# A change to a kernel

A Trainium2 kernel in Tile for eight cores. Each change is traced through the code before it is run; then its result is given, and at the end why.

## The inputs

From the reference program:

~~~python
kernel_name = 'mk_seq_postln_d1_jaxref_r4_906d6c'
~~~

The reference program's inputs, by name, type and shape, before any split over the cores:

~~~text
L0_attn_x: bfloat16 [8, 512, 256]
L0_attn_W_in: bfloat16 [256, 768]
L0_attn_b_in: bfloat16 [768]
L0_attn_short_w: bfloat16 [768, 3]
L0_attn_short_b: bfloat16 [768]
L0_attn_W1: bfloat16 [3, 64]
L0_attn_b1: bfloat16 [64]
L0_attn_f1: bfloat16 [64]
L0_attn_W2: bfloat16 [64, 64]
L0_attn_b2: bfloat16 [64]
L0_attn_f2: bfloat16 [64]
L0_attn_W3: bfloat16 [64, 256]
L0_attn_b3: bfloat16 [256]
L0_attn_filter_bias: bfloat16 [256]
L0_attn_W_out: bfloat16 [256, 256]
L0_attn_b_out: bfloat16 [256]
L0_ffn_gate_w: bfloat16 [16, 256]
L0_ffn_w1: bfloat16 [16, 128, 256]
L0_ffn_w3: bfloat16 [16, 128, 256]
L0_ffn_w2: bfloat16 [16, 256, 128]
L0_ffn_sw1: bfloat16 [128, 256]
L0_ffn_sw3: bfloat16 [128, 256]
L0_ffn_sw2: bfloat16 [256, 128]
~~~

## The kernel

This version passes the check below.

~~~python
import math
import ml_dtypes
import numpy as np
from concourse import mybir, bass
from concourse.libnrt import PhysicalAddress, get_dma_mask_from_physical, logical_to_physical_core_id
A = mybir.ActivationFunctionType
OP = mybir.AluOpType
F32, BF, F16, F32R = mybir.dt.float32, mybir.dt.bfloat16, mybir.dt.float16, mybir.dt.float32r
L, D, H = 512, 256, 128
RND = 12582912.0
TWO_PI = 6.283185
def input_shard_spec():
    s = ("core_a", "core_b", "hbm")
    return {
        "L0_attn_x": (s, None, None),
        "L0_ffn_w1": (s, None, None),
        "L0_ffn_w3": (s, None, None),
        "L0_ffn_w2": (s, None, None),
    }
def _consts():
    k = np.arange(256) + 0.5
    ang = 2 * np.pi * np.outer(np.arange(512), k) / 512
    f = np.concatenate([np.cos(ang), -np.sin(ang)], 1)
    part = lambda a: np.ascontiguousarray(a.reshape(-1, 128, a.shape[1]).transpose(1, 0, 2))
    fa = part(f[:256]).astype(np.float16)
    fb = part(-f[256:]).astype(np.float16)
    inv = part(f[:256].T).astype(np.float16)
    t = np.arange(L, dtype=np.float64) / (L - 1)
    i = np.arange(L, dtype=np.float64)
    ph = 1e-4 * 2 * np.pi * i / L
    pe = np.stack([t, np.cos(ph), -np.sin(ph), np.ones(L)])[:, ::-1] / (2 * np.pi)
    delta = np.abs(np.linspace(math.log(0.01) / 0.3, math.log(0.01) / 1.5, D))
    dec = np.exp(-t[:, None] * delta) * 2.0 ** (4 * (np.arange(L)[:, None] // 128))
    dec = part(dec).astype(np.float16)
    dout = part(np.exp(-delta[:, None] * (1 - t[None, :])) * 16.0).astype(np.float32)
    return dict(
        fa=fa, fb=fb, inv=inv, dec=dec, dout=dout,
        pe=np.ascontiguousarray(pe).astype(np.float32),
        i16=np.eye(128).astype(np.float16),
        ibf=np.eye(128).astype(ml_dtypes.bfloat16),
    )
def kernel(tc, ins, outs):
    nc = tc.nc
    V, S, G, T = nc.vector, nc.scalar, nc.gpsimd, nc.tensor
    I = {k.replace("L0_", ""): v for k, v in ins.items()}
    C = {k: nc.inline_tensor(v, name="c_" + k) for k, v in _consts().items()}
    with tc.tile_pool(name="sb", bufs=1) as sb, \
            tc.tile_pool(name="wk", bufs=3) as wk, \
            tc.tile_pool(name="dr", bufs=1, space=bass.MemoryType.DRAM) as dr, \
            tc.tile_pool(name="ps", bufs=1, space=bass.MemoryType.PSUM) as ps:
        def bank(dt=F32, tag="u", bufs=4):
            return ps.tile([128, 512 if dt in (F32, F32R) else 1024], dt, name="b_" + tag, tag=tag, bufs=bufs)
        fbank = lambda dt=F32: bank(dt, "f", 2)
        mbank = lambda dt=F32: bank(dt, "m", 2)
        mm = lambda out, l, r, st, sp: T.matmul(out, lhsT=l, rhs=r, start=st, stop=sp)
        p3 = lambda ap, n: ap.rearrange("p (a b) -> p a b", a=n)
        def load(eng, name, shape, src, dt=BF, dst=None):
            t_ = sb.tile(shape, dt, name=name)
            eng.dma_start(out=t_[:] if dst is None else dst(t_), in_=src)
            return t_
        def cload(eng, key, shape, dt):
            return load(eng, "k_" + key, shape, C[key][:], dt)
        xn = load(nc.sync, "xn", [128, 4, 256], I["attn_x"][0].rearrange("(n p) d -> p n d", p=128))
        ibf = cload(nc.scalar, "ibf", [128, 128], BF)
        f1b = load(nc.sync, "f1b", [4, 64], I["attn_f1"][:].unsqueeze(0).broadcast_to([4, 64]))
        w1a = load(nc.scalar, "w1a", [4, 64], I["attn_W1"][:], dst=lambda t_: t_[0:3, :])
        G.dma_start(out=w1a[3:4, :], in_=I["attn_b1"][:].unsqueeze(0))
        pe = cload(nc.sync, "pe", [4, 512], F32)
        wn = sb.tile([128, 2, 768], BF, name="wn")
        nc.scalar.dma_start(out=wn[:], in_=I["attn_W_in"][:].rearrange("(n p) w -> p n w", p=128))
        prm = sb.tile([6, 640], BF, name="prm")
        nc.sync.dma_start(out=prm[:, 0:384], in_=I["attn_short_w"][:].rearrange("(c p) k -> c (p k)", c=6))
        nc.scalar.dma_start(out=prm[:, 384:512], in_=I["attn_b_in"][:].rearrange("(c p) -> c p", c=6))
        G.dma_start(out=prm[:, 512:640], in_=I["attn_short_b"][:].rearrange("(c p) -> c p", c=6))
        w2a = load(nc.sync, "w2a", [65, 64], I["attn_W2"][:], dst=lambda t_: t_[0:64, :])
        G.dma_start(out=w2a[64:65, :], in_=I["attn_b2"][:].unsqueeze(0))
        sbz = sb.tile([128, 512], BF, name="sbz")
        junk = sb.tile([128, 512], BF, name="junk")
        V.memset(junk[:], 0.0)
        V.memset(sbz[:], 0.0)
        G.dma_start(out=sbz[0:1, :], in_=I["attn_short_b"][256:768].unsqueeze(0))
        prm2 = sb.tile([2, 256], BF, name="prm2")
        G.dma_start(out=prm2[:, 0:128], in_=I["attn_filter_bias"][:].rearrange("(n p) -> n p", n=2))
        G.dma_start(out=prm2[:, 128:256], in_=I["attn_b_out"][:].rearrange("(n p) -> n p", n=2))
        warm = sb.tile([128, 2], F32, name="warm")
        V.memset(warm[:], 0.0)
        S.activation(warm[:, 1:2], warm[:, 0:1], A.Silu)
        f2b = load(nc.scalar, "f2b", [65, 64], I["attn_f2"][:].unsqueeze(0).broadcast_to([65, 64]))
        dec = cload(nc.sync, "dec", [128, 4, 256], F16)
        i16 = cload(nc.sync, "i16", [128, 128], F16)
        fa = cload(nc.scalar, "fa", [128, 2, 512], F16)
        e1 = load(nc.sync, "e1", [128, 2, 256], I["ffn_w1"][:].rearrange("e h d -> h e d"))
        e3 = load(nc.sync, "e3", [128, 2, 256], I["ffn_w3"][:].rearrange("e h d -> h e d"))
        e2 = load(nc.sync, "e2", [128, 2, 2, 128], I["ffn_w2"][:].rearrange("e (n p) h -> p e n h", p=128))
        w3a = load(G, "w3a", [65, 256], I["attn_W3"][:], F16, dst=lambda t_: t_[0:64, :])
        G.dma_start(out=w3a[64:65, :], in_=I["attn_b3"][:].unsqueeze(0))
        inv = cload(nc.sync, "inv", [128, 4, 256], F16)
        wo_b = load(nc.sync, "wo_b", [128, 2, 256], I["attn_W_out"][:].rearrange("(n p) w -> p n w", p=128))
        dout = cload(nc.sync, "dout", [128, 2, 512], F32)
        fb = cload(nc.sync, "fb", [128, 2, 512], F16)
        gw = load(nc.sync, "gw", [16, 256], I["ffn_gate_w"][:])
        s1 = load(nc.sync, "s1", [128, 256], I["ffn_sw1"][:])
        s3 = load(nc.sync, "s3", [128, 256], I["ffn_sw3"][:])
        s2 = load(nc.sync, "s2", [128, 2, 128], I["ffn_sw2"][:].rearrange("(n p) h -> p n h", p=128))
        ones = sb.tile([128, 128], BF, name="ones")
        V.memset(ones[:], 1.0)
        negh = sb.tile([128, 2], F32, name="negh")
        V.memset(negh[:], -0.5)
        epst = sb.tile([128, 1], F32, name="epst")
        V.memset(epst[:], 1e-5)
        rnd = sb.tile([128, 1], F32, name="rnd")
        V.memset(rnd[:], RND)
        xT = sb.tile([128, 2, 512], F16, name="xT")
        h1a = sb.tile([65, 512], F32, name="h1a")
        V.memset(h1a[64:65, :], 1.0)
        uT = sb.tile([128, 6, 514], F16, name="uT")
        V.memset(uT[:, :, 0:2], 0.0)
        xTb = sb.tile([128, 2, 512], F16, name="xTb")
        h2 = sb.tile([128, 4, 65], F16, name="h2")
        V.memset(h2[:, :, 64:65], 1.0)
        land = sb.tile([128, 8, 4, 256], BF, name="land")
        for n in range(4):
            (V if n < 3 else G).memset(land[:, :, n, :], 0.0)
        def xpose(kc, copy):
            b = mbank(BF)
            for n in range(4):
                T.transpose(b[:, n * 128:n * 128 + 128], xn[:, n, kc * 128:kc * 128 + 128], ibf[:])
            copy(xT[:, kc, :], b[:, 0:512])
        par = sb.tile([128, 34], F32, name="par")
        parh = sb.tile([128, 18], F16, name="parh")
        dg = sb.tile([128, 6, 3, 128], F16, name="dg")
        def params():
            b = mbank(BF)
            for j in range(5):
                src = prm[:, j:384:3] if j < 3 else prm[:, 128 * j:128 * j + 128]
                T.transpose(b[:, 6 * j:6 * j + 6], src, ibf[0:6, 0:6])
            V.tensor_copy(parh[:], b[:, 0:18])
            V.tensor_copy(par[:, 0:30], b[:, 0:30])
        def params2_mm():
            b = fbank(BF)
            for j in range(2):
                T.transpose(b[:, 2 * j:2 * j + 2], prm2[:, 128 * j:128 * j + 128], ibf[0:2, 0:2])
            return b
        P_ = lambda j, c: par[:, 6 * j + c:6 * j + c + 1]
        fbias = par[:, 30:32]
        def diag(c0, eng):
            w = parh[:].rearrange("p (k c) -> p c k", k=3)[:, c0:c0 + 2, :]
            for c in range(2):
                eng.tensor_tensor(dg[:, c0 + c], ibf[:].unsqueeze(1).broadcast_to([128, 3, 128]),
                                  w[:, c, :].unsqueeze(2).broadcast_to([128, 3, 128]), OP.mult)
        def in_mm(c):
            b = bank()
            for kc in range(2):
                mm(b[:], wn[:, kc, 128 * c:128 * c + 128], xT[:, kc, :], kc == 0, kc == 1)
            return b
        def in_ev(c, b, eng):
            if eng is S:
                S.activation(uT[:, c, 2:514], b[:], A.Identity, bias=P_(3, c))
            else:
                V.tensor_scalar(uT[:, c, 2:514], b[:], P_(3, c), None, OP.add)
        red = {}
        def turns_tmp(key, src, np_, w):
            red[key] = wk.tile([np_, w], F32, name="tmp", tag="tmp")
            S.activation(red[key][:], src, A.Identity, bias=rnd[0:np_, :])
        def turns_sub(key, src, np_, w):
            n_ = sb.tile([np_, w], F32, name=key)
            V.scalar_tensor_tensor(n_[:], red[key][:], -RND, src, OP.add, OP.subtract)
            return n_
        w1f = sb.tile([4, 64], F32, name="w1f")
        w2f = sb.tile([65, 64], F32, name="w2f")
        K = [sb.tile([128, 1024], F16, name=f"K{i}") for i in range(2)]
        fh = [sb.tile([65, 512], F16, name=f"fh{i}") for i in range(2)]
        def keep_warm(b, n):
            for _ in range(n):
                mm(b[:], junk[:, 0:128], junk[:], True, True)
        def filt2_mm():
            b = fbank()
            for n in range(4):
                mm(b[:, 64 * n:64 * n + 64], h1a[:, 128 * n:128 * n + 128], w2f[:], True, True)
            return b
        def fh_mm(blk):
            b = fbank()
            if blk == 0:
                lst = [(0, fa, 0), (1, fa, 1)]
            else:
                lst = [(2, fa, 0), (3, fa, 1), (0, fb, 0), (1, fb, 1)]
            for j, (hc, f, c) in enumerate(lst):
                mm(b[0:65, :], h2[:, hc, :], f[:, c, :], j == 0, j == len(lst) - 1)
            return b
        def k_mm(blk, half):
            b = fbank()
            for j in range(2):
                c = half * 2 + j
                mm(b[:, 256 * j:256 * j + 256], fh[blk][:, 128 * c:128 * c + 128], w3a[:], True, True)
            return b
        def k_evac(blk, half, b, eng):
            dst = K[blk][:, 512 * half:512 * half + 512]
            if eng is S:
                S.activation(dst, b[:], A.Copy, scale=2.0 ** -6)
            else:
                V.tensor_scalar(dst, b[:], 2.0 ** -6, None, OP.mult)
        vm = sb.tile([128, 4, 256], F16, name="vm")
        def conv_mm(n):
            b = bank()
            mm(b[:], ones[:], sbz[:], True, False)
            for c in range(4):
                for k in range(3):
                    mm(b[:, 128 * c:128 * c + 128], uT[:, 2 + c, 128 * n + k:128 * n + k + 128], dg[:, 2 + c, k, :], False, (c, k) == (3, 2))
            return b
        x1d = [sb.tile([128, 256], F16, name=f"x1d{n}") for n in range(4)]
        def conv_x1(n, b):
            V.tensor_tensor(x1d[n][:], b[:, 0:256], dec[:, n, :], OP.mult)
        def conv_vm(n, b):
            V.scalar_tensor_tensor(vm[:, n, :], b[:, 256:512], 2.0 ** (-4 - 4 * n), x1d[n][:], OP.mult, OP.mult)
        Vf = [sb.tile([128, 1024], F16, name=f"V{i}") for i in range(2)]
        def v_mm(blk, half):
            b = bank()
            for j in range(2):
                c = half * 2 + j
                for tcn in range(2):
                    mm(b[:, 256 * j:256 * j + 256], fa[:, tcn, 128 * c:128 * c + 128], vm[:, 2 * blk + tcn, :], tcn == 0, tcn == 1)
            return b
        def v_ev(blk, half, b):
            S.activation(Vf[blk][:, 512 * half:512 * half + 512], b[:], A.Copy, scale=0.25)
        x0 = sb.tile([128, 2, 512], F32, name="x0")
        def x0_tap(c, k, eng):
            t_ = wk.tile([128, 512], F16, name=f"xt{k}")
            eng.tensor_scalar(t_[:], uT[:, c, k:k + 512], P_(k, c), P_(4, c) if k == 2 else 0.0, OP.mult, OP.add)
            return t_
        def x0_sum(c, ts, eng):
            eng.tensor_tensor(ts[0][:], ts[0][:], ts[1][:], OP.add)
            eng.tensor_tensor(x0[:, c, :], ts[0][:], ts[2][:], OP.add)
        def tr_mm(a1, a3, a2):
            b = mbank(BF)
            for n in range(2):
                T.transpose(b[:, 128 * n:128 * n + 128], a1(n), ibf[:])
                T.transpose(b[:, 256 + 128 * n:384 + 128 * n], a3(n), ibf[:])
                T.transpose(b[:, 512 + 128 * n:640 + 128 * n], a2(n), ibf[:])
            return b
        def tr_mm2(a1, a3, a2):
            b = tr_mm(a1, a3, a2)
            for kc in range(2):
                T.transpose(b[:, 768 + 16 * kc:784 + 16 * kc], gw[:, 128 * kc:128 * kc + 128], ibf[0:16, 0:16])
            return b
        mine = sb.tile([128, 2, 768], BF, name="mine")
        big = [sb.tile([128, 8, 768], BF, name=f"big{l}") for l in range(2)]
        shw = sb.tile([128, 768], BF, name="shw")
        gT = sb.tile([128, 2, 16], F16, name="gT")
        x2 = sb.tile([128, 4, 256], F16, name="x2")
        x2T = sb.tile([128, 2, 512], F16, name="x2T")
        cT = dr.tile([2, 16, 256], BF, name="cTd")
        cbc = sb.tile([128, 2, 16, 256], BF, name="cbc")
        m1 = sb.tile([128, 4, 1024], F16, name="m1")
        m0 = sb.tile([128, 2, 1024], F16, name="m0")
        P = [sb.tile([128, 1024], F16, name=f"P{i}") for i in range(3)]
        def cmul(eng, dst1, dst2, v, k):
            eng.tensor_tensor(dst1, v[:], k[:], OP.mult)
            eng.tensor_tensor(p3(dst2, 2), p3(v[:], 2), p3(k[:], 2)[:, ::-1, :], OP.mult)
        def csum(eng, dst, a, c):
            eng.tensor_tensor(dst[:, 0:512], a[:, 0:512], a[:, 512:1024], OP.subtract)
            eng.tensor_tensor(dst[:, 512:1024], c[:, 0:512], c[:, 512:1024], OP.add)
        class LN:
            def __init__(self, src, dst):
                self.src, self.dst = src, dst
            def stats(self):
                st = wk.tile([128, 6], F32, name="st")
                V.bn_stats(st[:], self.src)
                self.mv = wk.tile([128, 2], F32, name="mv")
                V.bn_aggr(self.mv[:], st[:])
                ve = wk.tile([128, 1], F32, name="ve")
                V.tensor_scalar(ve[:], self.mv[:, 1:2], 1e-5, None, OP.add)
                self.rs = wk.tile([128, 1], F32, name="rs")
                G.tensor_tensor(self.rs[:], ve[:], negh[:, 0:1], OP.pow)
            def norm(self):
                V.tensor_scalar(self.dst, self.src, self.mv[:, 0:1], self.rs[:], OP.subtract, OP.mult)
            def norm_act(self):
                nm = wk.tile([128, 1], F32, name="nm")
                G.tensor_scalar(nm[:], self.mv[:, 0:1], -1.0, 0.0, OP.mult, OP.add)
                G.tensor_tensor(nm[:], nm[:], self.rs[:], OP.mult)
                S.activation(self.dst, self.src, A.Identity, bias=nm[:], scale=self.rs[:])
            def stats_act(self):
                st = wk.tile([128, 6], F32, name="st")
                V.bn_stats(st[:], self.src)
                self.mv = wk.tile([128, 2], F32, name="mv")
                V.bn_aggr(self.mv[:], st[:])
                self.rs = wk.tile([128, 1], F32, name="rs")
                sd = wk.tile([128, 1], F32, name="sd")
                S.activation(sd[:], self.mv[:, 1:2], A.Sqrt, bias=epst[:])
                V.reciprocal(self.rs[:], sd[:])
        y = [sb.tile([128, 2, 256], F32R, name=f"y{i}") for i in range(2)]
        def inv_mm(ps_, h):
            b = fbank()
            n = 4 * len(ps_)
            for i in range(n):
                c4 = i % 4
                mm(b[:, 0:256], ps_[i // 4][:, 256 * c4 + 128 * h:256 * c4 + 128 * h + 128], inv[:, c4, :], i == 0, i == n - 1)
            return b
        def y_ev(blk, bs):
            tb = slice(256 * blk, 256 * blk + 256)
            ts = [wk.tile([128, 256], F32, name=f"t1{h}") for h in range(2)]
            for h in range(2):
                V.tensor_tensor(ts[h][:], bs[h][:, 0:256], dout[:, h, tb], OP.mult)
            for h in range(2):
                V.scalar_tensor_tensor(y[blk][:, h, :], ts[h][:], fbias[:, h:h + 1], x0[:, h, tb], OP.add, OP.mult)
        def res_mm(n):
            b = mbank()
            for kc in range(2):
                mm(b[:, 128 * kc:128 * kc + 128], xTb[:, kc, 128 * n:128 * n + 128], i16[:], kc == 0, False)
            return b
        def out_mm(n, h, b):
            blk, j = n // 2, n % 2
            mm(b[:, 0:256], y[blk][:, h, 128 * j:128 * j + 128], wo[:, h, :], False, h == 1)
        def x2t(n):
            bt = bank(F16)
            for kc in range(2):
                T.transpose(bt[:, 128 * kc:128 * kc + 128], x2[:, n, 128 * kc:128 * kc + 128], i16[:])
            return bt
        def x2t_ev(n, bt):
            S.copy(x2T[:, :, 128 * n:128 * n + 128], p3(bt[:, 0:256], 2))
        bc = lambda ap: ap.broadcast_to([128, 2, 16])
        class Gate:
            def __init__(self, blk):
                self.blk = blk
            def logits(self):
                self.b = mbank()
                for j in range(2):
                    n = 2 * self.blk + j
                    for kc in range(2):
                        mm(self.b[:, 16 * j:16 * j + 16], x2T[:, kc, 128 * n:128 * n + 128], gT[:, kc, :], kc == 0, kc == 1)
            def top(self):
                l3 = p3(self.b[:, 0:32], 2)
                top = wk.tile([128, 2, 8], F32, name="top")
                for j in range(2):
                    V.max(top[:, j, :], self.b[:, 16 * j:16 * j + 16])
                self.th = wk.tile([128, 2, 16], F32, name="th")
                V.tensor_tensor(self.th[:], l3, bc(top[:, :, 0:1]), OP.subtract)
                S.activation(self.th[:], self.th[:], A.Tanh, scale=0.5)
                self.mk = wk.tile([128, 2, 16], F32, name="mk")
                V.tensor_tensor(self.mk[:], l3, bc(top[:, :, 3:4]), OP.is_ge)
            def weights(self):
                th, mk = self.th, self.mk
                den = wk.tile([128, 2, 16], F32, name="den")
                sm = wk.tile([128, 2, 1], F32, name="sm")
                self.cw = wk.tile([128, 2, 16], BF, name="cw")
                return [
                    lambda: (V.tensor_scalar(den[:], th[:], -1.0, 1.0, OP.mult, OP.add),
                             V.scalar_tensor_tensor(th[:], th[:], 1.0, mk[:], OP.add, OP.mult),
                             V.reciprocal(den[:], den[:])),
                    lambda: V.tensor_tensor(th[:], th[:], den[:], OP.mult),
                    lambda: V.tensor_reduce(sm[:], th[:], mybir.AxisListType.X, OP.add),
                    lambda: V.reciprocal(sm[:], sm[:]),
                    lambda: V.tensor_tensor(self.cw[:], th[:], bc(sm[:]), OP.mult),
                ]
            def spread(self):
                bt = mbank(BF)
                for j in range(2):
                    T.transpose(bt[0:16, 128 * j:128 * j + 128], self.cw[:, j, :], ibf[:])
                cs = wk.tile([16, 256], BF, name="cs")
                S.copy(cs[:], bt[0:16, 0:256])
                nc.sync.dma_start(out=cT[self.blk], in_=cs[:])
                for l in range(2):
                    es = slice(8 * l, 8 * l + 8)
                    nc.sync.dma_start(out=cbc[:, self.blk, es], in_=cT[self.blk, es].unsqueeze(0).broadcast_to([128, 8, 256]))
        act = sb.tile([128, 2, 17, 256], BF, name="act")
        def up(blk, u):
            ba, bb = bank(), bank()
            units = [shw[:]] if u == 0 else [big[(u - 1) // 4][:, 2 * ((u - 1) % 4) + i, :] for i in range(2)]
            lo = 16 if u == 0 else 2 * (u - 1)
            n = len(units)
            dst = act[:, blk, lo:lo + n, :]
            xs = slice(256 * blk, 256 * blk + 256)
            for (bk, off) in ((ba, 0), (bb, 256)):
                for i, w in enumerate(units):
                    for kc in range(2):
                        mm(bk[:, 256 * i:256 * i + 256], w[:, off + 128 * kc:off + 128 * kc + 128], x2T[:, kc, xs], kc == 0, kc == 1)
            sl = wk.tile([128, 512], BF, name="sl")
            S.activation(sl[:, 0:256 * n], ba[:, 0:256 * n], A.Silu)
            V.tensor_tensor(dst, p3(sl[:, 0:256 * n], n), p3(bb[:, 0:256 * n], n), OP.mult)
        def cmb(blk, u, eng):
            lo = 2 * (u - 1)
            dst = act[:, blk, lo:lo + 2, :]
            eng.tensor_tensor(dst, dst, cbc[:, blk, lo:lo + 2, :], OP.mult)
        fin = sb.tile([128, 4, 256], BF, name="fin")
        def down(n):
            blk, j = n // 2, n % 2
            b = fbank()
            r = b[:, 0:256]
            for kc in range(2):
                mm(b[:, 128 * kc:128 * kc + 128], x2T[:, kc, 128 * n:128 * n + 128], i16[:], kc == 0, False)
            for i in range(17):
                e = (16, *range(16))[i]
                w = shw[:, 512:768] if e == 16 else big[e // 8][:, e % 8, 512:768]
                mm(r, act[:, blk, e, 128 * j:128 * j + 128], w, False, i == 16)
            return LN(r, fin[:, n, :])
        def send(n0, n1):
            with tc.collective(replica_groups=[list(range(8))], shared_outs=[land[:, :, n0:n1]], sems=1, alternate_barrier_sems=True) as cc:
                (r,) = cc.sems
                for arm in tc.SwitchCoreId([mybir.EngineType.Pool], n=256):
                    rank = arm.logical % 8
                    phys = lambda k: logical_to_physical_core_id(arm.logical - rank + k, arm.node_id_4, trn_type="TRN2")
                    pd = phys(0)
                    if rank != 0:
                        pa = PhysicalAddress.from_phys(pd)
                        m = get_dma_mask_from_physical(arm.pa.phys % 128, pd % 128)
                        cc.remote_dma(land[:, rank, n0:n1], fin[:, n0:n1], remote_sem=r, pid=pa.pnc, routing_id=pa.rid, dma_engine_mask=m)
                    else:
                        tot = sum(bin(get_dma_mask_from_physical(phys(k) % 128, pd % 128)).count("1") for k in range(1, 8))
                        cc.wait_entry_barrier(synchronizes=[land[:, :, n0:n1]])
                        cc.wait_inc(r, tot, acquire=[land[:, :, n0:n1]])
            o = outs[0][:].rearrange("b (n p) d -> p b n d", p=128)
            nc.sync.dma_start(out=o[:, 0, n0:n1], in_=fin[:, n0:n1])
            for n in range(n0, n1):
                nc.sync.dma_start(out=o[:, 1:5, n], in_=land[:, 1:5, n])
                (nc.scalar if n == 3 else nc.sync).dma_start(out=o[:, 5:8, n], in_=land[:, 5:8, n])
        ET = mybir.EngineType
        order = tc.manual_schedule(engines={ET.PE, ET.Activation, ET.DVE, ET.Pool})
        order.__enter__()
        keep_warm(fbank(), 8)
        V.tensor_tensor(w1f[:], w1a[:], f1b[:], OP.mult)
        xpose(0, V.tensor_copy)
        xpose(1, S.copy)
        b1 = fbank()
        mm(b1[0:64, :], w1f[:], pe[:], True, True)
        params()
        turns_tmp("n1", b1[0:64, :], 64, 512)
        bu = {2: in_mm(2)}
        n1 = turns_sub("n1", b1[0:64, :], 64, 512)
        in_ev(2, bu[2], S)
        for c in (3, 4, 5):
            bu[c] = in_mm(c)
        S.activation(h1a[0:64, :], n1[:], A.Sin, scale=-TWO_PI)
        V.scalar_tensor_tensor(w2f[:], w2a[:], 1.0 / (2 * math.pi), f2b[:], OP.mult, OP.mult)
        in_ev(3, bu[3], V)
        diag(2, V)
        in_ev(4, bu[4], S)
        in_ev(5, bu[5], S)
        diag(4, G)
        wo = sb.tile([128, 2, 256], F32R, name="wo")
        G.tensor_copy(wo[:], wo_b[:])
        bu[0] = in_mm(0)
        b2 = filt2_mm()
        turns_tmp("n2", b2[:, 0:256], 128, 256)
        cv = [conv_mm(0)]
        in_ev(0, bu[0], S)
        n2 = turns_sub("n2", b2[:, 0:256], 128, 256)
        ts0 = [x0_tap(0, k, G) for k in range(3)]
        x0_sum(0, ts0, G)
        S.activation(h2[:, :, 0:64], p3(n2[:], 4), A.Sin, scale=-TWO_PI)
        cv.append(conv_mm(1))
        conv_x1(0, cv[0])
        conv_vm(0, cv[0])
        bf0 = fh_mm(0)
        bu[1] = in_mm(1)
        conv_x1(1, cv[1])
        conv_vm(1, cv[1])
        S.copy(fh[0][:], bf0[0:65, :])
        in_ev(1, bu[1], S)
        bt = [tr_mm(lambda n: e1[:, 0, 128 * n:128 * n + 128], lambda n: e3[:, 0, 128 * n:128 * n + 128], lambda n: e2[:, 0, n, :])]
        V.tensor_copy(mine[:, 0, :], bt[0][:, 0:768])
        bv = [v_mm(0, 0)]
        bk = [k_mm(0, 0), k_mm(0, 1)]
        bv.append(v_mm(0, 1))
        v_ev(0, 0, bv[0])
        ts1 = [x0_tap(1, k, V) for k in range(2)]
        k_evac(0, 1, bk[1], V)
        k_evac(0, 0, bk[0], S)
        v_ev(0, 1, bv[1])
        ts1.append(x0_tap(1, 2, V))
        x0_sum(1, ts1, G)
        bf1 = fh_mm(1)
        bt.append(tr_mm(lambda n: e1[:, 1, 128 * n:128 * n + 128], lambda n: e3[:, 1, 128 * n:128 * n + 128], lambda n: e2[:, 1, n, :]))
        bp = params2_mm()
        cv = {2: conv_mm(2)}
        S.copy(fh[1][:], bf1[0:65, :])
        S.copy(mine[:, 1, :], bt[1][:, 0:768])
        gather = tc.collective(replica_groups=[list(range(8))], shared_outs=[big[0][:], big[1][:]], sems=2)
        cc = gather.__enter__()
        incs = [cc.remote_dma_broadcast_einops(big[l][:], mine[:, l, :], remote_sem=cc.sems[l], repeat="R p f -> S p R f")
                for l in range(2)]
        cmul(V, m0[:, 0, :], m0[:, 1, :], Vf[0], K[0])
        csum(V, P[0], m0[:, 0, :], m0[:, 1, :])
        V.tensor_copy(par[:, 30:34], bp[:, 0:4])
        conv_x1(2, cv[2])
        ib = [inv_mm(P[0:1], 0), inv_mm(P[0:1], 1)]
        for kc in range(2):
            S.activation(xTb[:, kc, :], xT[:, kc, :], A.Identity, bias=par[:, 32 + kc:33 + kc])
        y_ev(0, ib)
        conv_vm(2, cv[2])
        bt = tr_mm2(lambda n: s1[:, 128 * n:128 * n + 128], lambda n: s3[:, 128 * n:128 * n + 128], lambda n: s2[:, n, :])
        bk = [k_mm(1, 0), k_mm(1, 1)]
        cv[3] = conv_mm(3)
        k_evac(1, 0, bk[0], S)
        k_evac(1, 1, bk[1], S)
        S.copy(shw[:], bt[:, 0:768])
        for kc in range(2):
            S.copy(gT[:, kc, :].rearrange("p (l r) -> p l r", l=2), bt[:, 768 + 16 * kc:784 + 16 * kc].rearrange("p (r l) -> p l r", l=2))
        rb = [res_mm(0), res_mm(1)]
        for h in range(2):
            for j in range(2):
                out_mm(j, h, rb[j])
        conv_x1(3, cv[3])
        ln = [LN(rb[j][:, 0:256], x2[:, j, :]) for j in range(2)]
        ln[0].stats()
        conv_vm(3, cv[3])
        ln[1].stats()
        bv = [v_mm(1, 0), v_mm(1, 1)]
        v_ev(1, 0, bv[0])
        v_ev(1, 1, bv[1])
        G.tensor_tensor(m1[:, 2, :], Vf[1][:], K[0][:], OP.mult)
        ln[0].norm()
        ln[1].norm()
        bx = [x2t(0), x2t(1)]
        x2t_ev(0, bx[0])
        x2t_ev(1, bx[1])
        cmul(V, m1[:, 0, :], m1[:, 1, :], Vf[0], K[1])
        V.tensor_tensor(p3(m1[:, 3, :], 2), p3(Vf[1][:], 2), p3(K[0][:], 2)[:, ::-1, :], OP.mult)
        ga = Gate(0)
        ga.logits()
        up(0, 0)
        ga.top()
        cc.wait_inc(cc.sems[0], incs[0], acquire=[big[0][:]])
        V.tensor_tensor(m1[:, 0:2, :], m1[:, 0:2, :], m1[:, 2:4, :], OP.add)
        gw_ = ga.weights()
        up(0, 1)
        gw_[0]()
        csum(V, P[1], m1[:, 0, :], m1[:, 1, :])
        gw_[1]()
        ib = [inv_mm(P[1:2], 0), inv_mm(P[1:2], 1)]
        up(0, 2)
        gw_[2]()
        y_ev(1, ib)
        gw_[3]()
        up(0, 3)
        gw_[4]()
        rb = [res_mm(2), res_mm(3)]
        for h in range(2):
            for j in range(2):
                out_mm(2 + j, h, rb[j])
        cc.wait_inc(cc.sems[1], incs[1], acquire=[big[1][:]])
        gather.__exit__(None, None, None)
        up(0, 4)
        ln = [LN(rb[j][:, 0:256], x2[:, 2 + j, :]) for j in range(2)]
        ln[0].stats()
        ln[1].stats()
        up(0, 5)
        ln[0].norm_act()
        ln[1].norm_act()
        ga.spread()
        up(0, 6)
        up(0, 7)
        bx = [x2t(2), x2t(3)]
        x2t_ev(2, bx[0])
        x2t_ev(3, bx[1])
        up(0, 8)
        gb = Gate(1)
        gb.logits()
        gb.top()
        gw_ = gb.weights()
        up(1, 0)
        gw_[0]()
        for u in (2, 4, 6, 8):
            cmb(0, u, G)
        cmb(0, 1, V)
        gw_[1]()
        up(1, 1)
        gw_[2]()
        cmb(0, 3, V)
        gw_[3]()
        up(1, 2)
        gw_[4]()
        cmb(0, 5, V)
        up(1, 3)
        gb.spread()
        cmb(0, 7, V)
        up(1, 4)
        l0 = down(0)
        l0.stats()
        up(1, 5)
        l0.norm_act()
        for u in (2, 4):
            cmb(1, u, G)
        up(1, 6)
        cmb(1, 1, V)
        cmb(1, 3, V)
        l1 = down(1)
        cmb(1, 5, V)
        cmb(1, 6, V)
        l1.stats()
        up(1, 7)
        l1.norm_act()
        up(1, 8)
        cmb(1, 7, V)
        cmb(1, 8, V)
        S.activation(warm[:, 1:2], warm[:, 0:1], A.Sqrt)
        l2 = down(2)
        l2.stats_act()
        l2.norm()
        l3 = down(3)
        l3.stats_act()
        l3.norm()
        order.__exit__(None, None, None)
        send(0, 2)
        send(2, 3)
        send(3, 4)
~~~

## The check

Each version is built for the chip and then run in the instruction-level simulator with its race detector on. The run must end, and the outputs must be finite and agree with the reference within bounds. A version can fail by a data race, a semaphore race, a deadlock, NaN or inf, wrong values, a read of memory that it has not written, or a refusal by the build. The simulator fills memory that was never written with NaN and refuses most reads of bytes that still belong to an earlier tile. Tile gives a tile its slot at its first write; tiles of one tag take their slots in the order in which the code first writes them, while other ready work may be reordered; a deadlock over slots is found when the kernel is built. The race detector takes semaphore waits and drains, with what follows from them, as order. Queue order serves between TensorE's matmuls and transposes, except in the row-tile case below; on another engine it does not order a compute instruction's write after an earlier compute instruction's read, whatever the distance. It also counts as data races, when nothing orders them, two engines on one PSUM bank and 32-partition quadrant, reads included; two matmuls from different row tiles of one tiling mode into one bank and quadrant; and two Pool instructions in which different Q7 cores both read or both write the same 16 partitions, the cores being counted from each operand's start partition. A wait on an engine's compute instruction covers its earlier compute instructions. Most reads of SBUF or PSUM bytes last written under another tensor's name are refused, padding included.

## Change 1, to the kernel above

~~~diff
--- before.py
+++ after.py
@@ -60,12 +60,18 @@
             return t_
         def cload(eng, key, shape, dt):
             return load(eng, "k_" + key, shape, C[key][:], dt)
+        junk = sb.tile([128, 512], BF, name="junk")
+        V.memset(junk[:], 0.0)
         xn = load(nc.sync, "xn", [128, 4, 256], I["attn_x"][0].rearrange("(n p) d -> p n d", p=128))
         ibf = cload(nc.scalar, "ibf", [128, 128], BF)
+        pe = sb.tile([128, 512], F32, name="pe")
+        V.memset(pe[:], 0.0)
+        w1f = sb.tile([128, 64], F32, name="w1f")
+        V.memset(w1f[:], 0.0)
         f1b = load(nc.sync, "f1b", [4, 64], I["attn_f1"][:].unsqueeze(0).broadcast_to([4, 64]))
         w1a = load(nc.scalar, "w1a", [4, 64], I["attn_W1"][:], dst=lambda t_: t_[0:3, :])
         G.dma_start(out=w1a[3:4, :], in_=I["attn_b1"][:].unsqueeze(0))
-        pe = cload(nc.sync, "pe", [4, 512], F32)
+        nc.sync.dma_start(out=pe[0:4, :], in_=C["pe"][:])
         wn = sb.tile([128, 2, 768], BF, name="wn")
         nc.scalar.dma_start(out=wn[:], in_=I["attn_W_in"][:].rearrange("(n p) w -> p n w", p=128))
         prm = sb.tile([6, 640], BF, name="prm")
@@ -75,8 +81,6 @@
         w2a = load(nc.sync, "w2a", [65, 64], I["attn_W2"][:], dst=lambda t_: t_[0:64, :])
         G.dma_start(out=w2a[64:65, :], in_=I["attn_b2"][:].unsqueeze(0))
         sbz = sb.tile([128, 512], BF, name="sbz")
-        junk = sb.tile([128, 512], BF, name="junk")
-        V.memset(junk[:], 0.0)
         V.memset(sbz[:], 0.0)
         G.dma_start(out=sbz[0:1, :], in_=I["attn_short_b"][256:768].unsqueeze(0))
         prm2 = sb.tile([2, 256], BF, name="prm2")
@@ -104,8 +108,6 @@
         s2 = load(nc.sync, "s2", [128, 2, 128], I["ffn_sw2"][:].rearrange("(n p) h -> p n h", p=128))
         ones = sb.tile([128, 128], BF, name="ones")
         V.memset(ones[:], 1.0)
-        negh = sb.tile([128, 2], F32, name="negh")
-        V.memset(negh[:], -0.5)
         epst = sb.tile([128, 1], F32, name="epst")
         V.memset(epst[:], 1e-5)
         rnd = sb.tile([128, 1], F32, name="rnd")
@@ -119,8 +121,10 @@
         h2 = sb.tile([128, 4, 65], F16, name="h2")
         V.memset(h2[:, :, 64:65], 1.0)
         land = sb.tile([128, 8, 4, 256], BF, name="land")
-        for n in range(4):
-            (V if n < 3 else G).memset(land[:, :, n, :], 0.0)
+        V.memset(land[:, :, 0, :], 0.0)
+        V.tensor_tensor(w1f[0:4, :], w1a[:], f1b[:], OP.mult)
+        G.memset(land[:, :, 2, :], 0.0)
+        G.memset(land[:, :, 3, :], 0.0)
         def xpose(kc, copy):
             b = mbank(BF)
             for n in range(4):
@@ -166,7 +170,6 @@
             n_ = sb.tile([np_, w], F32, name=key)
             V.scalar_tensor_tensor(n_[:], red[key][:], -RND, src, OP.add, OP.subtract)
             return n_
-        w1f = sb.tile([4, 64], F32, name="w1f")
         w2f = sb.tile([65, 64], F32, name="w2f")
         K = [sb.tile([128, 1024], F16, name=f"K{i}") for i in range(2)]
         fh = [sb.tile([65, 512], F16, name=f"fh{i}") for i in range(2)]
@@ -188,7 +191,7 @@
                 mm(b[0:65, :], h2[:, hc, :], f[:, c, :], j == 0, j == len(lst) - 1)
             return b
         def k_mm(blk, half):
-            b = fbank()
+            b = bank() if blk else fbank()
             for j in range(2):
                 c = half * 2 + j
                 mm(b[:, 256 * j:256 * j + 256], fh[blk][:, 128 * c:128 * c + 128], w3a[:], True, True)
@@ -200,10 +203,11 @@
             else:
                 V.tensor_scalar(dst, b[:], 2.0 ** -6, None, OP.mult)
         vm = sb.tile([128, 4, 256], F16, name="vm")
-        def conv_mm(n):
-            b = bank()
-            mm(b[:], ones[:], sbz[:], True, False)
-            for c in range(4):
+        def conv_mm(n, part=None, b=None):
+            if part != 1:
+                b = bank()
+                mm(b[:], ones[:], sbz[:], True, False)
+            for c in (range(4) if part is None else (0, 1) if part == 0 else (2, 3)):
                 for k in range(3):
                     mm(b[:, 128 * c:128 * c + 128], uT[:, 2 + c, 128 * n + k:128 * n + k + 128], dg[:, 2 + c, k, :], False, (c, k) == (3, 2))
             return b
@@ -222,23 +226,29 @@
             return b
         def v_ev(blk, half, b):
             S.activation(Vf[blk][:, 512 * half:512 * half + 512], b[:], A.Copy, scale=0.25)
-        x0 = sb.tile([128, 2, 512], F32, name="x0")
+        x0 = sb.tile([128, 2, 512], F32R, name="x0")
+        dx0 = sb.tile([128, 2, 512], F32, name="dx0")
         def x0_tap(c, k, eng):
             t_ = wk.tile([128, 512], F16, name=f"xt{k}")
             eng.tensor_scalar(t_[:], uT[:, c, k:k + 512], P_(k, c), P_(4, c) if k == 2 else 0.0, OP.mult, OP.add)
             return t_
-        def x0_sum(c, ts, eng):
+        def x0_add(ts, eng):
             eng.tensor_tensor(ts[0][:], ts[0][:], ts[1][:], OP.add)
-            eng.tensor_tensor(x0[:, c, :], ts[0][:], ts[2][:], OP.add)
-        def tr_mm(a1, a3, a2):
-            b = mbank(BF)
+        def x0_fin(c, blk, ts):
+            tb = slice(256 * blk, 256 * blk + 256)
+            G.tensor_tensor(x0[:, c, tb], ts[0][:, tb], ts[2][:, tb], OP.add)
+        def x0_dec(c, blk):
+            tb = slice(256 * blk, 256 * blk + 256)
+            G.tensor_tensor(dx0[:, c, tb], x0[:, c, tb], dout[:, c, tb], OP.mult)
+        def tr_mm(a1, a3, a2, b=None):
+            b = mbank(BF) if b is None else b
             for n in range(2):
                 T.transpose(b[:, 128 * n:128 * n + 128], a1(n), ibf[:])
                 T.transpose(b[:, 256 + 128 * n:384 + 128 * n], a3(n), ibf[:])
                 T.transpose(b[:, 512 + 128 * n:640 + 128 * n], a2(n), ibf[:])
             return b
         def tr_mm2(a1, a3, a2):
-            b = tr_mm(a1, a3, a2)
+            b = tr_mm(a1, a3, a2, bank(BF))
             for kc in range(2):
                 T.transpose(b[:, 768 + 16 * kc:784 + 16 * kc], gw[:, 128 * kc:128 * kc + 128], ibf[0:16, 0:16])
             return b
@@ -253,12 +263,21 @@
         m1 = sb.tile([128, 4, 1024], F16, name="m1")
         m0 = sb.tile([128, 2, 1024], F16, name="m0")
         P = [sb.tile([128, 1024], F16, name=f"P{i}") for i in range(3)]
+        q4 = lambda ap: ap.rearrange("p (a b c) -> p a b c", a=2, b=2)
+        def hsl(h):
+            return slice(128 * h, 128 * h + 128)
+        def mul_re(eng, dst, v, k, h):
+            eng.tensor_tensor(p3(dst, 4)[:, :, hsl(h)], p3(v[:], 4)[:, :, hsl(h)], p3(k[:], 4)[:, :, hsl(h)], OP.mult)
+        def mul_im(eng, dst, v, k, h):
+            for r in range(2):
+                eng.tensor_tensor(q4(dst)[:, r, :, hsl(h)], q4(v[:])[:, r, :, hsl(h)], q4(k[:])[:, 1 - r, :, hsl(h)], OP.mult)
         def cmul(eng, dst1, dst2, v, k):
             eng.tensor_tensor(dst1, v[:], k[:], OP.mult)
             eng.tensor_tensor(p3(dst2, 2), p3(v[:], 2), p3(k[:], 2)[:, ::-1, :], OP.mult)
-        def csum(eng, dst, a, c):
-            eng.tensor_tensor(dst[:, 0:512], a[:, 0:512], a[:, 512:1024], OP.subtract)
-            eng.tensor_tensor(dst[:, 512:1024], c[:, 0:512], c[:, 512:1024], OP.add)
+        def csum(eng, dst, a, c, h=None):
+            cut = (lambda t_, r: t_[:, 512 * r:512 * r + 512]) if h is None else (lambda t_, r: q4(t_)[:, r, :, hsl(h)])
+            eng.tensor_tensor(cut(dst, 0), cut(a, 0), cut(a, 1), OP.subtract)
+            eng.tensor_tensor(cut(dst, 1), cut(c, 0), cut(c, 1), OP.add)
         class LN:
             def __init__(self, src, dst):
                 self.src, self.dst = src, dst
@@ -267,10 +286,8 @@
                 V.bn_stats(st[:], self.src)
                 self.mv = wk.tile([128, 2], F32, name="mv")
                 V.bn_aggr(self.mv[:], st[:])
-                ve = wk.tile([128, 1], F32, name="ve")
-                V.tensor_scalar(ve[:], self.mv[:, 1:2], 1e-5, None, OP.add)
                 self.rs = wk.tile([128, 1], F32, name="rs")
-                G.tensor_tensor(self.rs[:], ve[:], negh[:, 0:1], OP.pow)
+                G.tensor_scalar(self.rs[:], self.mv[:, 1:2], 1e-5, -0.5, OP.add, OP.pow)
             def norm(self):
                 V.tensor_scalar(self.dst, self.src, self.mv[:, 0:1], self.rs[:], OP.subtract, OP.mult)
             def norm_act(self):
@@ -295,23 +312,34 @@
                 c4 = i % 4
                 mm(b[:, 0:256], ps_[i // 4][:, 256 * c4 + 128 * h:256 * c4 + 128 * h + 128], inv[:, c4, :], i == 0, i == n - 1)
             return b
-        def y_ev(blk, bs):
-            tb = slice(256 * blk, 256 * blk + 256)
-            ts = [wk.tile([128, 256], F32, name=f"t1{h}") for h in range(2)]
-            for h in range(2):
-                V.tensor_tensor(ts[h][:], bs[h][:, 0:256], dout[:, h, tb], OP.mult)
-            for h in range(2):
-                V.scalar_tensor_tensor(y[blk][:, h, :], ts[h][:], fbias[:, h:h + 1], x0[:, h, tb], OP.add, OP.mult)
+        def y_ev(blk, h, b):
+            V.tensor_tensor(y[blk][:, h, :], b[:, 0:256], dx0[:, h, 256 * blk:256 * blk + 256], OP.mult)
         def res_mm(n):
             b = mbank()
+            for h in range(2):
+                mm(b[:, 0:256], x0[:, h, 128 * n:128 * n + 128], wo2[:, h, :], h == 0, False)
             for kc in range(2):
-                mm(b[:, 128 * kc:128 * kc + 128], xTb[:, kc, 128 * n:128 * n + 128], i16[:], kc == 0, False)
+                mm(b[:, 128 * kc:128 * kc + 128], xTb[:, kc, 128 * n:128 * n + 128], i16[:], False, False)
             return b
         def out_mm(n, h, b):
             blk, j = n // 2, n % 2
             mm(b[:, 0:256], y[blk][:, h, 128 * j:128 * j + 128], wo[:, h, :], False, h == 1)
+        class LNPair:
+            def __init__(self, srcs, dsts):
+                self.srcs, self.dsts = srcs, dsts
+                self.mv = wk.tile([128, 2, 2], F32, name="mvp")
+                self.rs = wk.tile([128, 2], F32, name="rsp")
+            def stats(self):
+                st = [wk.tile([128, 6], F32, name=f"stp{j}") for j in range(2)]
+                for j in range(2):
+                    V.bn_stats(st[j][:], self.srcs[j])
+                for j in range(2):
+                    V.bn_aggr(self.mv[:, j, :], st[j][:])
+                G.tensor_scalar(self.rs[:], self.mv[:, :, 1], 1e-5, -0.5, OP.add, OP.pow)
+            def norm(self, j):
+                V.tensor_scalar(self.dsts[j], self.srcs[j], self.mv[:, j, 0:1], self.rs[:, j:j + 1], OP.subtract, OP.mult)
         def x2t(n):
-            bt = bank(F16)
+            bt = fbank(F16)
             for kc in range(2):
                 T.transpose(bt[:, 128 * kc:128 * kc + 128], x2[:, n, 128 * kc:128 * kc + 128], i16[:])
             return bt
@@ -415,10 +443,10 @@
         ET = mybir.EngineType
         order = tc.manual_schedule(engines={ET.PE, ET.Activation, ET.DVE, ET.Pool})
         order.__enter__()
-        keep_warm(fbank(), 8)
-        V.tensor_tensor(w1f[:], w1a[:], f1b[:], OP.mult)
+        keep_warm(fbank(), 5)
         xpose(0, V.tensor_copy)
-        xpose(1, S.copy)
+        xpose(1, V.tensor_copy)
+        V.memset(land[:, :, 1, :], 0.0)
         b1 = fbank()
         mm(b1[0:64, :], w1f[:], pe[:], True, True)
         params()
@@ -435,16 +463,16 @@
         in_ev(4, bu[4], S)
         in_ev(5, bu[5], S)
         diag(4, G)
-        wo = sb.tile([128, 2, 256], F32R, name="wo")
-        G.tensor_copy(wo[:], wo_b[:])
         bu[0] = in_mm(0)
         b2 = filt2_mm()
         turns_tmp("n2", b2[:, 0:256], 128, 256)
         cv = [conv_mm(0)]
         in_ev(0, bu[0], S)
+        bp = params2_mm()
         n2 = turns_sub("n2", b2[:, 0:256], 128, 256)
+        V.tensor_copy(par[:, 30:34], bp[:, 0:4])
         ts0 = [x0_tap(0, k, G) for k in range(3)]
-        x0_sum(0, ts0, G)
+        x0_add(ts0, G)
         S.activation(h2[:, :, 0:64], p3(n2[:], 4), A.Sin, scale=-TWO_PI)
         cv.append(conv_mm(1))
         conv_x1(0, cv[0])
@@ -457,6 +485,12 @@
         in_ev(1, bu[1], S)
         bt = [tr_mm(lambda n: e1[:, 0, 128 * n:128 * n + 128], lambda n: e3[:, 0, 128 * n:128 * n + 128], lambda n: e2[:, 0, n, :])]
         V.tensor_copy(mine[:, 0, :], bt[0][:, 0:768])
+        gather = tc.collective(replica_groups=[list(range(8))], shared_outs=[big[0][:], big[1][:]], sems=2)
+        cc = gather.__enter__()
+        cast = lambda l: cc.remote_dma_broadcast_einops(big[l][:], mine[:, l, :], remote_sem=cc.sems[l], repeat="R p f -> S p R f")
+        incs = [cast(0)]
+        x0_fin(0, 0, ts0)
+        x0_dec(0, 0)
         bv = [v_mm(0, 0)]
         bk = [k_mm(0, 0), k_mm(0, 1)]
         bv.append(v_mm(0, 1))
@@ -466,97 +500,115 @@
         k_evac(0, 0, bk[0], S)
         v_ev(0, 1, bv[1])
         ts1.append(x0_tap(1, 2, V))
-        x0_sum(1, ts1, G)
+        x0_add(ts1, V)
+        bt.append(tr_mm(lambda n: e1[:, 1, 128 * n:128 * n + 128], lambda n: e3[:, 1, 128 * n:128 * n + 128], lambda n: e2[:, 1, n, :]))
+        S.copy(mine[:, 1, :], bt[1][:, 0:768])
         bf1 = fh_mm(1)
-        bt.append(tr_mm(lambda n: e1[:, 1, 128 * n:128 * n + 128], lambda n: e3[:, 1, 128 * n:128 * n + 128], lambda n: e2[:, 1, n, :]))
-        bp = params2_mm()
-        cv = {2: conv_mm(2)}
         S.copy(fh[1][:], bf1[0:65, :])
-        S.copy(mine[:, 1, :], bt[1][:, 0:768])
-        gather = tc.collective(replica_groups=[list(range(8))], shared_outs=[big[0][:], big[1][:]], sems=2)
-        cc = gather.__enter__()
-        incs = [cc.remote_dma_broadcast_einops(big[l][:], mine[:, l, :], remote_sem=cc.sems[l], repeat="R p f -> S p R f")
-                for l in range(2)]
-        cmul(V, m0[:, 0, :], m0[:, 1, :], Vf[0], K[0])
-        csum(V, P[0], m0[:, 0, :], m0[:, 1, :])
-        V.tensor_copy(par[:, 30:34], bp[:, 0:4])
-        conv_x1(2, cv[2])
-        ib = [inv_mm(P[0:1], 0), inv_mm(P[0:1], 1)]
+        x0_fin(1, 0, ts1)
+        x0_dec(1, 0)
+        incs.append(cast(1))
+        wo = sb.tile([128, 2, 256], F32R, name="wo")
+        wo2 = sb.tile([128, 2, 256], F32R, name="wo2")
+        for h in range(2):
+            G.tensor_scalar(wo2[:, h, :], wo_b[:, h, :], fbias[:, h:h + 1], 0.0, OP.mult, OP.add)
+        S.copy(wo[:], wo_b[:])
+        mul_re(V, m0[:, 0, :], Vf[0], K[0], 0)
+        mul_im(V, m0[:, 1, :], Vf[0], K[0], 0)
+        mul_re(V, m0[:, 0, :], Vf[0], K[0], 1)
+        csum(V, P[0], m0[:, 0, :], m0[:, 1, :], 0)
+        mul_im(V, m0[:, 1, :], Vf[0], K[0], 1)
+        csum(V, P[0], m0[:, 0, :], m0[:, 1, :], 1)
+        ib = [inv_mm(P[0:1], 0)]
+        cv = {2: conv_mm(2, 0)}
+        ib.append(inv_mm(P[0:1], 1))
+        bk = [k_mm(1, 0), k_mm(1, 1)]
         for kc in range(2):
-            S.activation(xTb[:, kc, :], xT[:, kc, :], A.Identity, bias=par[:, 32 + kc:33 + kc])
-        y_ev(0, ib)
-        conv_vm(2, cv[2])
-        bt = tr_mm2(lambda n: s1[:, 128 * n:128 * n + 128], lambda n: s3[:, 128 * n:128 * n + 128], lambda n: s2[:, n, :])
-        bk = [k_mm(1, 0), k_mm(1, 1)]
-        cv[3] = conv_mm(3)
+            V.tensor_scalar(xTb[:, kc, :], xT[:, kc, :], par[:, 32 + kc:33 + kc], None, OP.add)
+        y_ev(0, 0, ib[0])
+        y_ev(0, 1, ib[1])
         k_evac(1, 0, bk[0], S)
         k_evac(1, 1, bk[1], S)
-        S.copy(shw[:], bt[:, 0:768])
-        for kc in range(2):
-            S.copy(gT[:, kc, :].rearrange("p (l r) -> p l r", l=2), bt[:, 768 + 16 * kc:784 + 16 * kc].rearrange("p (r l) -> p l r", l=2))
         rb = [res_mm(0), res_mm(1)]
         for h in range(2):
             for j in range(2):
                 out_mm(j, h, rb[j])
+        conv_mm(2, 1, cv[2])
+        bt = tr_mm2(lambda n: s1[:, 128 * n:128 * n + 128], lambda n: s3[:, 128 * n:128 * n + 128], lambda n: s2[:, n, :])
+        S.copy(shw[:], bt[:, 0:768])
+        for kc in range(2):
+            S.copy(gT[:, kc, :].rearrange("p (l r) -> p l r", l=2), bt[:, 768 + 16 * kc:784 + 16 * kc].rearrange("p (r l) -> p l r", l=2))
+        conv_x1(2, cv[2])
+        conv_vm(2, cv[2])
+        cv[3] = conv_mm(3)
+        for c in range(2):
+            x0_fin(c, 1, (ts0, ts1)[c])
+        ln = LNPair([rb[j][:, 0:256] for j in range(2)], [x2[:, j, :] for j in range(2)])
+        ln.stats()
         conv_x1(3, cv[3])
-        ln = [LN(rb[j][:, 0:256], x2[:, j, :]) for j in range(2)]
-        ln[0].stats()
         conv_vm(3, cv[3])
-        ln[1].stats()
-        bv = [v_mm(1, 0), v_mm(1, 1)]
+        ln.norm(0)
+        ln.norm(1)
+        bx = [x2t(0)]
+        bv = [v_mm(1, 0)]
+        bx.append(x2t(1))
+        bv.append(v_mm(1, 1))
+        x2t_ev(0, bx[0])
+        x2t_ev(1, bx[1])
+        G.tensor_tensor(m1[:, 0, :], Vf[0][:], K[1][:], OP.mult)
+        cc.wait_inc(cc.sems[0], incs[0], acquire=[big[0][:]])
+        G.tensor_tensor(p3(m1[:, 1, :], 2), p3(Vf[0][:], 2), p3(K[1][:], 2)[:, ::-1, :], OP.mult)
+        csum(G, P[1], m1[:, 0, :], m1[:, 1, :])
+        for c in range(2):
+            x0_dec(c, 1)
+        cc.wait_inc(cc.sems[1], incs[1], acquire=[big[1][:]])
+        gather.__exit__(None, None, None)
         v_ev(1, 0, bv[0])
         v_ev(1, 1, bv[1])
-        G.tensor_tensor(m1[:, 2, :], Vf[1][:], K[0][:], OP.mult)
-        ln[0].norm()
-        ln[1].norm()
-        bx = [x2t(0), x2t(1)]
-        x2t_ev(0, bx[0])
-        x2t_ev(1, bx[1])
-        cmul(V, m1[:, 0, :], m1[:, 1, :], Vf[0], K[1])
-        V.tensor_tensor(p3(m1[:, 3, :], 2), p3(Vf[1][:], 2), p3(K[0][:], 2)[:, ::-1, :], OP.mult)
         ga = Gate(0)
         ga.logits()
         up(0, 0)
         ga.top()
-        cc.wait_inc(cc.sems[0], incs[0], acquire=[big[0][:]])
-        V.tensor_tensor(m1[:, 0:2, :], m1[:, 0:2, :], m1[:, 2:4, :], OP.add)
+        V.tensor_tensor(m1[:, 2, :], Vf[1][:], K[0][:], OP.mult)
+        up(0, 1)
+        V.tensor_tensor(p3(m1[:, 3, :], 2), p3(Vf[1][:], 2), p3(K[0][:], 2)[:, ::-1, :], OP.mult)
         gw_ = ga.weights()
-        up(0, 1)
         gw_[0]()
-        csum(V, P[1], m1[:, 0, :], m1[:, 1, :])
+        up(0, 2)
         gw_[1]()
-        ib = [inv_mm(P[1:2], 0), inv_mm(P[1:2], 1)]
-        up(0, 2)
+        V.tensor_tensor(P[2][:, 0:512], m1[:, 2, 0:512], m1[:, 2, 512:1024], OP.subtract)
         gw_[2]()
-        y_ev(1, ib)
+        V.tensor_tensor(P[2][:, 512:1024], m1[:, 3, 0:512], m1[:, 3, 512:1024], OP.add)
         gw_[3]()
+        V.tensor_tensor(P[2][:, 0:512], P[2][:, 0:512], P[1][:, 0:512], OP.add)
+        gw_[4]()
         up(0, 3)
-        gw_[4]()
+        V.tensor_tensor(P[2][:, 512:1024], P[2][:, 512:1024], P[1][:, 512:1024], OP.add)
+        up(0, 4)
+        ga.spread()
         rb = [res_mm(2), res_mm(3)]
+        ib = [inv_mm(P[2:3], 0), inv_mm(P[2:3], 1)]
+        y_ev(1, 0, ib[0])
+        y_ev(1, 1, ib[1])
+        up(0, 5)
         for h in range(2):
             for j in range(2):
                 out_mm(2 + j, h, rb[j])
-        cc.wait_inc(cc.sems[1], incs[1], acquire=[big[1][:]])
-        gather.__exit__(None, None, None)
-        up(0, 4)
-        ln = [LN(rb[j][:, 0:256], x2[:, 2 + j, :]) for j in range(2)]
-        ln[0].stats()
-        ln[1].stats()
-        up(0, 5)
-        ln[0].norm_act()
-        ln[1].norm_act()
-        ga.spread()
+        ln = LNPair([rb[j][:, 0:256] for j in range(2)], [x2[:, 2 + j, :] for j in range(2)])
+        ln.stats()
         up(0, 6)
+        ln.norm(0)
+        ln.norm(1)
         up(0, 7)
+        up(0, 8)
         bx = [x2t(2), x2t(3)]
         x2t_ev(2, bx[0])
         x2t_ev(3, bx[1])
-        up(0, 8)
         gb = Gate(1)
         gb.logits()
         gb.top()
+        up(1, 0)
         gw_ = gb.weights()
-        up(1, 0)
         gw_[0]()
         for u in (2, 4, 6, 8):
             cmb(0, u, G)
@@ -568,29 +620,29 @@
         gw_[3]()
         up(1, 2)
         gw_[4]()
-        cmb(0, 5, V)
         up(1, 3)
         gb.spread()
+        cmb(0, 5, V)
         cmb(0, 7, V)
         up(1, 4)
         l0 = down(0)
         l0.stats()
         up(1, 5)
-        l0.norm_act()
+        l0.norm()
         for u in (2, 4):
             cmb(1, u, G)
         up(1, 6)
         cmb(1, 1, V)
+        up(1, 7)
         cmb(1, 3, V)
-        l1 = down(1)
+        up(1, 8)
         cmb(1, 5, V)
         cmb(1, 6, V)
-        l1.stats()
-        up(1, 7)
-        l1.norm_act()
-        up(1, 8)
+        l1 = down(1)
         cmb(1, 7, V)
         cmb(1, 8, V)
+        l1.stats()
+        l1.norm()
         S.activation(warm[:, 1:2], warm[:, 0:1], A.Sqrt)
         l2 = down(2)
         l2.stats_act()
~~~

### Trace

1. The hunks, in diff order.
 - `junk` moves first. `pe` and `w1f` become 128-row zeroed tiles, with a DMA into `pe[0:4]`.
 - `negh` goes. Memsets of `land` are redistributed, and the `w1f` product moves before the manual schedule.
 - `k_mm(1, …)` uses tag u. `conv_mm` gains parts.
 - `x0` becomes F32R, `dx0` and `x0_dec` are new, and the x0 sum splits into `x0_add` and `x0_fin`. `tr_mm2` uses tag u.
 - `mul_re`, `mul_im` and a half-wise `csum` appear.
 - LN uses one Pool `pow`. `y_ev` works per half, `res_mm` adds `x0` times `wo2`, `LNPair` is new, and `x2t` uses tag f.
 - The schedule changes: `params2_mm` earlier, gather opened earlier, wo/wo2 later, spectral work redistributed, waits moved, tail reordered.

2. First matmul. `V.memset(pe[:], 0.0)` precedes `nc.sync.dma_start(out=pe[0:4, :], …)` on the same tile, so Tile orders the overlap. `w1f` is zeroed, then rows 0:4 get `w1a*f1b`. K is now 128 with zeros in rows 4..127, so nothing unwritten is read and the sum is unchanged. `keep_warm` reads `junk`, which is memset.

3. Removed names. `negh` was read only in `LN.stats`, now `G.tensor_scalar(self.rs[:], self.mv[:, 1:2], 1e-5, -0.5, OP.add, OP.pow)`. That is (var+eps)^-0.5, all operands in SBUF on Pool, legal there. `land` block 1 is memset in the manual section and blocks 0, 2, 3 before it; all four are written before `send`.

4. Algebra of y. Before: (conv*dout + fbias)*x0, times wo. Now: `y_ev` gives conv*dx0 with dx0 = x0*dout, and `res_mm` adds x0 times `wo2`, where `wo2[:, h, :]` is `wo_b[:, h, :]` scaled per partition by `fbias[:, h:h + 1]`. The contraction index of wo is the same (h, partition) as fbias, so the result is equal. Both operands of the new matmul are F32R, and `wo`, `y` already have that type.

5. Written-bits in `res_mm`. h=0 starts on columns 0:256 and clears the bank. h=1 adds, the two xTb/i16 matmuls add to 0:128 and 128:256 with start False, and `out_mm` adds, stopping at h==1. Every column has its bit set by the first matmul. Correct.

6. Split conv. `conv_mm(2, 0)` opens a bank, seeds 512 columns with the bias, and adds c=0,1; `conv_mm(2, 1, cv[2])` skips the seed and adds c=2,3, stopping at (3,2). Does another group clear that bank in between? Matmuls in between go to f, m and two further u banks. `conv_x1(2, cv[2])` comes after part 1. Closed.

7. Spectral halves. For h=0, `mul_re` touches `[:, :, 0:128]` of four 256-column chunks. `mul_im` takes v[r]*k[1-r], and `csum` does re-im and sum. `inv_mm(P[0:1], 0)` reads columns 256*c4 + 0..127, exactly those written. h=1 writes 128..255 of each chunk. `q4(dst)` calls rearrange on the tile `P[0]` itself, as tensor handles allow. For the second block, P[1] is V0*K1, P[2] is V1*K0, then P[2] += P[1]. This equals the former sum.

8. PSUM slots, tag f (2), in PE order: warm, b1, b2, bp, fh0, k00, k01, fh1, inv0, inv1, x2t0, x2t1, inv, inv, x2t2, x2t3, downs. bp waits for `n1` (S and V reads). fh0 waits for b2's `n2`. k00 waits for the `par[:, 30:34]` copy, and k01 for the fh0 copy. fh1 waits for the first to end of `k_evac(0, 0)` on S, queued after `v_ev(0, 0, …)`, whose matmul precedes, and `k_evac(0, 1)` on V; inv0 waits for the other; inv1 waits for the fh1 copy, before which S copies `mine[:, 1]`, whose transposes precede `fh_mm(1)` on PE. x2t0 waits for `y_ev(0,0)`. No wait points to a later PE instruction.

9. Tag u (4): bu2, bu3, bu4, bu5, bu0, conv0, conv1, bu1, v00, v01, conv2, k10, k11, tr2, conv3, v10, v11, then ups. At worst conv2 takes conv1's slot (V read early), k10 takes bu1's (`in_ev(1)`), k11 takes v00's, tr2 takes v01's (`v_ev(0, 1)`), and conv3 takes conv2's, after `conv_vm(2)` on V. Before that V has only `y_ev(0, …)`, whose inverse matmuls are earlier. At worst v10 and v11 wait for the k_evacs on S. `up(0, 0)` waits for the shw/gT copies and `conv_vm(3)`; `up(0, 1)` for `v_ev(1, 0)` and `v_ev(1, 1)`, which stand before the first Silu of the ups on S. No cycle.

10. Tag m (2): xpose0, xpose1, params, tr0, tr1, res0, res1, logits, spread, res2, res3, logits, spread. First logits waits for `ln.norm(0)`, spread for `ln.norm(1)`; res2 waits for `ga.top`, res3 for the `cs` copy. Second logits waits for the later `ln.norm(0)`, traced before `bx`. Closed.

11. Pool order. Could `wait_inc` block a producer it needs? `cast(0)` needs `mine[:, 0]` from V and `cast(1)` needs `mine[:, 1]` from S, both early. `cc.wait_inc(cc.sems[0], incs[0], …)` follows both casts, so every core has sent before it waits. Work between the waits (m1, P[1], x0_dec) needs Vf[0], K[1], dout and x0 only. x0_fin(c, 1) stands before the LNPair `pow`, and `ln.stats` on V needs only `out_mm`. `up(0, 1)` reads big[0] after the acquire, and `up(0, 5)` the first unit of big[1], after its own. Each semaphore has one wait and only its own l's increments.

12. Pool operands all start at partition 0, so no two Q7 cores touch each other's partitions. None is in PSUM. `x0_dec` reads F32R as input; it is a 4-byte float and the Trainium skill does not say otherwise. `S.copy(wo[:], wo_b[:])` writes F32R from ScalarE, like y from VectorE.

13. Lifetimes. ts0 and ts1 live until `x0_fin(c, 1)`; tags xt0..xt2 have 3 slots and only two users each. LNPair uses its tags twice within 3. SBUF: dx0 4096 and wo2 2048 bytes added, t10/t11 6 × 1024 removed; the balance is small.

14. Tail. cmb(0, 1..8) are all issued before `down(0)`. cmb(1): 2, 4 on Pool; 1, 3, 5, 6, 7, 8 on V; each after its own `up(1, u)` and before `down(2)`. `down(1)` reads block 0 only. `l0.norm` and `l1.norm` on V release f slots before `down(2)` and `down(3)`.

15. Row tiles. `tr_mm2` mixes K=128 transposes and K=16 ones in one bank, now tag u; all start at row 0, so no second row position of one mode appears. Two engines on one bank are kept apart by Tile's tracking; cv[2] is read by V only after its last matmul.

16. No fault was found. The riskiest new access is the x0/wo2 seed of the residual bank, closed by `h == 0` starting over all 256 columns; next is the moved gather waits, closed because both casts precede them on Pool. Residual doubt lies in F32R operands on Pool and ScalarE. The forecast is a pass.

Verdict before the run: it passes the check (chance of passing: 80 in 100).

### Result

The version was refused by the build.

~~~text
AssertionError: tensor_scalar on nc.gpsimd: op0=add and op1=pow must each be one of bypass, add, subtract, mult, max, min, is_equal, is_gt, is_ge, is_le, is_lt, the Pool engine's TENSOR_SCALAR op set (neuron-cc: NCC_IXCG966 "Instruction engine check failed (Pool)"; a bit-vector op pair is a Vector-engine-only form there, NCC_IBIR766). not_equal and the bit-vector ops run on nc.vector.tensor_scalar; divide, pow, mod and abs_max on neither engine's tensor_scalar
~~~

## Trying a fix

The message names `tensor_scalar` on `nc.gpsimd` with op0=add and op1=pow; pow is outside the Pool op set it lists, and it adds that pow runs on neither engine's `tensor_scalar`. The change wrote that pair twice: in `LN.stats`, replacing a Vector add of 1e-5 and a Pool `tensor_tensor` pow against `negh`, and in the new `LNPair.stats`. The first call made is the pair's `ln.stats()` after `conv_mm(3)`; `l0.stats()` comes later, so mending one place would leave the other to be refused. A repair can supply (var + 1e-5)^-0.5 by the form that the passing kernel built. Moving the line to Vector would not do. The pair needs two exponent columns, which `negh` of shape [128, 2] holds. The other Pool `tensor_scalar` calls use mult and add.

~~~diff
--- before.py
+++ after.py
@@ -109,4 +109,6 @@
         ones = sb.tile([128, 128], BF, name="ones")
         V.memset(ones[:], 1.0)
+        negh = sb.tile([128, 2], F32, name="negh")
+        V.memset(negh[:], -0.5)
         epst = sb.tile([128, 1], F32, name="epst")
         V.memset(epst[:], 1e-5)
@@ -288,5 +290,7 @@
                 V.bn_aggr(self.mv[:], st[:])
                 self.rs = wk.tile([128, 1], F32, name="rs")
-                G.tensor_scalar(self.rs[:], self.mv[:, 1:2], 1e-5, -0.5, OP.add, OP.pow)
+                ve = wk.tile([128, 1], F32, name="ve")
+                V.tensor_scalar(ve[:], self.mv[:, 1:2], 1e-5, None, OP.add)
+                G.tensor_tensor(self.rs[:], ve[:], negh[:, 0:1], OP.pow)
             def norm(self):
                 V.tensor_scalar(self.dst, self.src, self.mv[:, 0:1], self.rs[:], OP.subtract, OP.mult)
@@ -336,5 +340,7 @@
                 for j in range(2):
                     V.bn_aggr(self.mv[:, j, :], st[j][:])
-                G.tensor_scalar(self.rs[:], self.mv[:, :, 1], 1e-5, -0.5, OP.add, OP.pow)
+                ve = wk.tile([128, 2], F32, name="vep")
+                V.tensor_scalar(ve[:], self.mv[:, :, 1], 1e-5, None, OP.add)
+                G.tensor_tensor(self.rs[:], ve[:], negh[:], OP.pow)
             def norm(self, j):
                 V.tensor_scalar(self.dsts[j], self.srcs[j], self.mv[:, j, 0:1], self.rs[:, j:j + 1], OP.subtract, OP.mult)
~~~

Both refused calls become a Vector add and the Pool `tensor_tensor` pow that built before, with equal [128, 2] shapes for the pair. The new Vector adds directly follow `bn_aggr` and wait for nothing later, so no cycle arises. Only `negh`, `ve` and `vep` take space, a few hundred bytes at most per partition. Code traced after the first refusal, above all the second block, the moved gather waits and the slots, has not been shown to pass; a hidden fault there is the main risk. Chance of passing: 79 in 100.

The patched version passed the check.

The run confirms that both `stats` methods build with `negh`, a Vector add and a Pool `tensor_tensor` pow, and that the rest of the change passes the simulator with its race detector; the patched version was not run on a chip. The patch cures the fault and adds no order beyond the data's own. It gives up the fused instruction and the removal of `negh`. The code shows no third place to mend.

## Why change 1 failed

The rule that decides is a limit of the instruction form: an op that Pool takes in `tensor_tensor` need not be in its `tensor_scalar` set, whatever the operands and the arithmetic. It comes from the build's check of the op pair. Before the change, `G.tensor_tensor(self.rs[:], ve[:], negh[:, 0:1], OP.pow)`, after a separate Vector add, kept the power out of that form.

On a chip. The build refuses this version, so no program exists and nothing reaches a chip.

The trace in hindsight. Step 3 went wrong. It quoted the deciding line and closed it with "all operands in SBUF on Pool, legal there". It checked memory and arithmetic and assumed that the instruction form accepts the op. The diff showed the doubt: the removed line used `pow` in `tensor_tensor` with a tile of -0.5, and the other printed Pool `tensor_scalar` calls use only `OP.mult, OP.add`. `OP.pow` thus stood in a new instruction form with no printed precedent, which called for a flag; the exact op list is in the message.

Step 12 looked at start partitions, PSUM and F32R types, and never at op pairs. Step 16 put the residual doubt on F32R operands, which the patched version keeps and which passed.

Step 11 is false in its model: `cc.wait_inc` by default executes nothing and holds none of the Pool work between the waits here; later accesses to the acquired `big` buffers wait. Its conclusion of no blocking stands; step 16 repeats the same model where it closes the gather waits.

Step 9 says that before `conv_vm(2)` V has only `y_ev(0, …)`; V also runs the `xTb` adds and `conv_x1(2, cv[2])` there. What these read comes from earlier PE work too, so its conclusion of no cycle holds, and the patched version built without a deadlock.

To carry over. When a change fuses two steps into one instruction or moves an op such as `pow` from `tensor_tensor` to `tensor_scalar`, check that op against the set allowed for that engine and that instruction form, besides operands and arithmetic.
